# A change to a kernel

A Trainium2 kernel in Tile for eight cores. Each change is traced through the code before it is run; then its result is given, and at the end why.

## The inputs

From the reference program:

~~~python
kernel_name = 'mk_hybrid_d1_jaxref_r4_1ec242'
~~~

The reference program's inputs, by name, type and shape, before any split over the cores:

~~~text
L0_attn_a_x: bfloat16 [16, 512, 256]
L0_attn_a_w_qkv: bfloat16 [256, 768]
L0_attn_a_b_qkv: bfloat16 [768]
L0_attn_a_w_out: bfloat16 [256, 256]
L0_attn_a_b_out: bfloat16 [256]
L0_attn_b_Wq: bfloat16 [256, 512]
L0_attn_b_bq: bfloat16 [512]
L0_attn_b_Wk: bfloat16 [256, 512]
L0_attn_b_bk: bfloat16 [512]
L0_attn_b_Wv: bfloat16 [256, 512]
L0_attn_b_bv: bfloat16 [512]
L0_attn_b_Wg: bfloat16 [256, 512]
L0_attn_b_bg: bfloat16 [512]
L0_attn_b_Wo: bfloat16 [512, 256]
L0_attn_b_bo: bfloat16 [256]
L0_ffn_Wg: bfloat16 [16, 256]
L0_ffn_bias_corr: bfloat16 [16]
L0_ffn_W1: bfloat16 [16, 128, 256]
L0_ffn_W2: bfloat16 [16, 256, 128]
L0_ffn_Ws1: bfloat16 [256, 256]
L0_ffn_Ws2: bfloat16 [256, 256]
~~~

## The kernel

This version passes the check below.

~~~python
import concourse.bass as bass
import concourse.tile as tile
from concourse import mybir
BF = mybir.dt.bfloat16
F32 = mybir.dt.float32
ACTF = mybir.ActivationFunctionType
ALU = mybir.AluOpType
AX = mybir.AxisListType
NB = 2
S = 512
T = 4
D = 256
NH = 16
E = 16
EPS = 1e-5
LO = (0, 256, 640, 512)
GO = (0, 512, 1024, 896)
def input_shard_spec():
    return {"L0_attn_a_x": (("core_a", "core_b", "hbm"), None, None)}
class K:
    pass
def setup(tc, k, ins):
    nc = tc.nc
    c = k.const
    k.xin = c.tile([128, NB, T, D], BF, name="xin")
    wqkv = c.tile([128, 2, 768], BF, name="wqkv")
    xv = ins["L0_attn_a_x"].rearrange("b (t p) d -> b p t d", p=128)
    nc.sync.dma_start(out=k.xin[:, 0], in_=xv[0])
    nc.scalar.dma_start(out=wqkv[:], in_=ins["L0_attn_a_w_qkv"].rearrange("(k p) n -> p k n", p=128))
    nc.sync.dma_start(out=k.xin[:, 1], in_=xv[1])
    k.ident = c.tile([128, 128], BF, name="ident")
    nc.gpsimd.memset(k.ident[:], 0.0)
    nc.gpsimd.affine_select(
        out=k.ident[:], in_=k.ident[:], compare_op=ALU.not_equal, fill=1.0,
        base=0, pattern=[[-1, 128]], channel_multiplier=1,
    )
    k.mhalf = c.tile([128, T], F32, name="mhalf")
    nc.gpsimd.memset(k.mhalf[:], -0.5)
    k.band = c.tile([128, 192], BF, name="band")
    nc.gpsimd.memset(k.band[:], 1.0)
    nc.gpsimd.affine_select(
        out=k.band[:], in_=k.band[:], compare_op=ALU.is_ge, fill=0.0, base=0,
        pattern=[[1, 192]], channel_multiplier=-1,
    )
    nc.gpsimd.affine_select(
        out=k.band[:], in_=k.band[:], compare_op=ALU.is_ge, fill=0.0, base=64,
        pattern=[[-1, 192]], channel_multiplier=1,
    )
    k.band2 = c.tile([128, 320], BF, name="band2")
    nc.vector.tensor_copy(out=k.band2[:, 0:128], in_=k.band[:, 0:128])
    nc.vector.tensor_copy(out=k.band2[:, 128:320], in_=k.band[:])
    bqkv = ins["L0_attn_a_b_qkv"]
    qkb = c.tile([128, 8], BF, name="qkb")
    nc.vector.memset(qkb[:], 0.0)
    src = bqkv[0:512].rearrange("(qk t g d) -> g d (qk t)", qk=2, t=4, g=4)
    with nc.allow_non_contiguous_dma("small bias"):
        for g in range(4):
            nc.sync.dma_start(out=qkb[32 * g:32 * g + 16, :], in_=src[g])
    k.qkb = c.tile([128, 8], F32, name="qkbf")
    nc.vector.tensor_scalar(out=k.qkb[:, 0:4], in0=qkb[:, 0:4], scalar1=0.25, scalar2=None, op0=ALU.mult)
    nc.vector.tensor_copy(out=k.qkb[:, 4:8], in_=qkb[:, 4:8])
    k.wq = c.tile([128, 2, 512], BF, name="wqpad")
    k.wk = c.tile([128, 2, 512], BF, name="wkpad")
    for kk in range(2):
        for dst, o, sc in ((k.wk, 256, 1.0), (k.wq, 0, 0.25)):
            nc.vector.tensor_scalar(
                out=dst[:, kk].rearrange("p (h r d) -> p h r d", r=2, d=16),
                in0=wqkv[:, kk, o:o + 256].rearrange("p (h d) -> p h d", d=16).unsqueeze(2).to_broadcast([128, NH, 2, 16]),
                scalar1=sc, scalar2=None, op0=ALU.mult,
            )
    k.wv = wqkv
    k.va = [c.tile([128, T, NH, 17], BF, name=f"va{b}") for b in range(NB)]
    for b in range(NB):
        nc.vector.memset(k.va[b][:].rearrange("p t h d -> p (t h) d")[:, :, 16:17], 1.0)
    k.pt = [k.ov.tile([128, 4, 896], BF, name=f"ptl{n}", offset=n * 7168) for n in range(4)]
    for p in k.pt:
        for j in range(3):
            nc.vector.memset(p[:, :, LO[j] + 192:LO[j] + 256], 0.0)
    k.ptl = [[k.pt[(3 * b + g) % 4] for g in range(3)] for b in range(NB)]
def setup2(tc, k, ins):
    nc = tc.nc
    c = k.const
    bqkv = ins["L0_attn_a_b_qkv"]
    k.wout = c.tile([128, 2, D], BF, name="wout")
    nc.sync.dma_start(out=k.wout[:], in_=ins["L0_attn_a_w_out"].rearrange("(k p) n -> p k n", p=128))
    boutb = c.tile([128, D], BF, name="boutb")
    nc.sync.dma_start(out=boutb[:], in_=ins["L0_attn_a_b_out"].partition_broadcast(128))
    bvc = c.tile([128, 2], BF, name="bvc")
    with nc.allow_non_contiguous_dma("small bias"):
        nc.sync.dma_start(out=bvc[:], in_=bqkv[512:768].rearrange("(k p) -> p k", p=128))
    bvb = c.tile([128, 2, 128], BF, name="bvb")
    nc.vector.tensor_copy(out=bvb[:], in_=bvc[:].unsqueeze(2).to_broadcast([128, 2, 128]))
    ps = k.mm.tile([128, 512], F32, name="mmps", tag="mm")
    for kk in range(2):
        nc.tensor.matmul(ps[:, 0:D], lhsT=bvb[:, kk, :], rhs=k.wout[:, kk, :], start=kk == 0, stop=kk == 1)
    k.b1 = c.tile([128, D], F32, name="b1")
    nc.vector.tensor_tensor(out=k.b1[:], in0=ps[:, 0:D], in1=boutb[:], op=ALU.add)
    k.res = [k.resp.tile([128, T, D], F32, name=f"resA{b}", tag="x", bufs=5) for b in range(NB)]
    for b in range(NB):
        nc.gpsimd.tensor_tensor(
            out=k.res[b][:], in0=k.xin[:, b],
            in1=k.b1[:].unsqueeze(1).to_broadcast([128, T, D]), op=ALU.add,
        )
    yield
def setup_ffn(tc, k, ins):
    nc = tc.nc
    c = k.const
    w1n = k.ov.tile([128, 18, D], BF, name="w1n", offset=38912)
    nc.sync.dma_start(out=w1n[:, 0:16, :], in_=ins["L0_ffn_W1"].rearrange("e i h -> i e h"))
    nc.sync.dma_start(out=w1n[:, 16:18, :], in_=ins["L0_ffn_Ws1"].rearrange("(e i) h -> i e h", e=2))
    w2n = k.ov.tile([128, 18, 2, 128], BF, name="w2n", offset=38912 + 9216)
    for m in range(2):
        nc.sync.dma_start(
            out=w2n[:, 0:16, m, :],
            in_=ins["L0_ffn_W2"].rearrange("e (m p) i -> m p e i", p=128)[m],
        )
    for m in range(2):
        nc.sync.dma_start(
            out=w2n[:, 16:18, m, :],
            in_=ins["L0_ffn_Ws2"].rearrange("(m p) (e i) -> m p e i", p=128, e=2)[m],
        )
    wgn = k.stage.tile([16, D], BF, name="wgn")
    nc.sync.dma_start(out=wgn[:], in_=ins["L0_ffn_Wg"])
    ecb = c.tile([128, E], BF, name="ecb")
    nc.sync.dma_start(out=ecb[:], in_=ins["L0_ffn_bias_corr"].partition_broadcast(128))
    k.ecb = c.tile([128, E], F32, name="ecbf")
    nc.vector.tensor_copy(out=k.ecb[:], in_=ecb[:])
    k.wg = c.tile([128, 2, E], BF, name="wgT")
    ps = k.mm.tile([128, 1024], BF, name="mmps", tag="mm")
    for kk in range(2):
        nc.tensor.transpose(ps[:, kk * 16:(kk + 1) * 16], wgn[:, kk * 128:(kk + 1) * 128], k.ident[0:16, 0:16])
    nc.vector.tensor_copy(out=k.wg[:].rearrange("p k e -> p (k e)"), in_=ps[:, 0:32])
    k.w1 = c.tile([128, 18, 2, 128], BF, name="w1T")
    k.w2 = c.tile([128, 18, 2, 128], BF, name="w2T")
    n = 0
    order = [4, 0, 1, 2, 3]
    for g in order:
        e0, ne = g * 4, (4 if g < 4 else 2)
        for dst, src in ((k.w1, w1n), (k.w2, w2n)):
            ps = k.mm.tile([128, 8, 128], BF, name="mmps", tag="mm")
            for e in range(ne):
                for kk in range(2):
                    s = src[:, e0 + e, kk * 128:(kk + 1) * 128] if src is w1n else src[:, e0 + e, kk, :]
                    nc.tensor.transpose(ps[:, e * 2 + kk, :], s, k.ident[:])
            o = dst[:, e0:e0 + ne].rearrange("p e k i -> p (e k) i")
            if n % 2 == 0:
                nc.scalar.copy(out=o, in_=ps[:, 0:2 * ne])
            else:
                nc.vector.tensor_copy(out=o, in_=ps[:, 0:2 * ne])
            n += 1
            yield
    k.cwt = [c.tile([128, T, 128], BF, name=f"rcw{n}") for n in range(2)]
    k.ncw = 0
    for t in k.cwt:
        nc.gpsimd.memset(t[:], 0.0)
    k.lt = c.tile([128, 4, 4], F32, name="ltm")
    nc.gpsimd.memset(k.lt[:], 1.0)
    nc.gpsimd.affine_select(
        out=k.lt[:], in_=k.lt[:], compare_op=ALU.is_gt, fill=0.0, base=0,
        pattern=[[1, 4], [-1, 4]], channel_multiplier=0,
    )
def setup_b(tc, k, ins):
    nc = tc.nc
    c = k.const
    wn = {}
    for nm in ("Wq", "Wk", "Wv", "Wg"):
        pool = k.stage if nm in ("Wq", "Wk") else c
        wn[nm] = pool.tile([128, 2, 512], BF, name="b" + nm)
        nc.sync.dma_start(out=wn[nm][:], in_=ins["L0_attn_b_" + nm].rearrange("(k p) n -> p k n", p=128))
    k.bwv, k.bwg = wn["Wv"], wn["Wg"]
    k.bwo = c.tile([128, 4, D], BF, name="bWo")
    nc.sync.dma_start(out=k.bwo[:], in_=ins["L0_attn_b_Wo"].rearrange("(k p) n -> p k n", p=128))
    cols = k.stage.tile([128, 3, 4], BF, name="bcols")
    with nc.allow_non_contiguous_dma("small bias"):
        for n, nm in enumerate(("bq", "bk", "bg")):
            nc.sync.dma_start(out=cols[:, n, :], in_=ins["L0_attn_b_" + nm].rearrange("(d p) -> p d", p=128))
    k.bg = c.tile([128, 4], F32, name="bbg")
    nc.vector.tensor_scalar(out=k.bg[:], in0=cols[:, 2, :], scalar1=0.5, scalar2=None, op0=ALU.mult)
    k.bv = c.tile([128, 512], BF, name="bbv")
    nc.gpsimd.memset(k.bv[:], 0.0)
    nc.sync.dma_start(out=k.bv[0:1, :], in_=ins["L0_attn_b_bv"].rearrange("(o n) -> o n", o=1))
    bo = c.tile([128, D], BF, name="bbo")
    nc.sync.dma_start(out=bo[:], in_=ins["L0_attn_b_bo"].partition_broadcast(128))
    k.bo = bo
    wT = {}
    for nm in ("Wq", "Wk"):
        wT[nm] = k.stage.tile([128, 4, 2, 128], BF, name="T" + nm)
        ps = k.mm.tile([128, 8, 128], BF, name="mmps", tag="mm")
        for d in range(4):
            for kk in range(2):
                nc.tensor.transpose(ps[:, d * 2 + kk, :], wn[nm][:, kk, d * 128:(d + 1) * 128], k.ident[:])
        nc.scalar.copy(out=wT[nm][:].rearrange("p d k i -> p (d k) i"), in_=ps[:])
        yield
    k.M = c.tile([128, 2, D], BF, name="bM")
    for m in range(2):
        ps = k.mm.tile([128, 512], F32, name="mmps", tag="mm")
        for d in range(4):
            nc.tensor.matmul(
                ps[:, 0:D], lhsT=wT["Wq"][:, d, m, :], rhs=wT["Wk"][:, d].rearrange("p k i -> p (k i)"),
                start=d == 0, stop=d == 3,
            )
        nc.vector.tensor_copy(out=k.M[:, m, :], in_=ps[:, 0:D])
        yield
    k.u = c.tile([128, 2], F32, name="bu")
    k.w = c.tile([128, 2, 128], BF, name="bw")
    k.c0 = c.tile([128, 1], F32, name="bc0")
    bqb = k.stage.tile([128, 4, 128], BF, name="bqb")
    nc.vector.tensor_copy(out=bqb[:], in_=cols[:, 0, :].unsqueeze(2).to_broadcast([128, 4, 128]))
    for dst, nm, bcol in ((k.u, "Wk", 0), (k.w, "Wq", 1)):
        for m in range(2):
            ps = k.mm.tile([128, 512], F32, name="mmps", tag="mm")
            for d in range(4):
                nc.tensor.matmul(ps[:, 0:1], lhsT=wT[nm][:, d, m, :], rhs=cols[:, bcol, d:d + 1], start=d == 0, stop=d == 3)
            if nm == "Wk":
                nc.vector.tensor_copy(out=dst[:, m:m + 1], in_=ps[:, 0:1])
            else:
                nc.vector.tensor_copy(out=dst[:, m, :], in_=ps[:, 0:1].to_broadcast([128, 128]))
    ps = k.mm.tile([128, 512], F32, name="mmps", tag="mm")
    for d in range(4):
        nc.tensor.matmul(ps[:, 0:1], lhsT=bqb[:, d, :], rhs=cols[:, 1, d:d + 1], start=d == 0, stop=d == 3)
    nc.vector.tensor_copy(out=k.c0[:], in_=ps[:, 0:1])
    k.ones = c.tile([128, 128], BF, name="ones")
    nc.gpsimd.memset(k.ones[:], 1.0)
    k.row0 = c.tile([128, 128], BF, name="row0")
    nc.gpsimd.memset(k.row0[:], 0.0)
    nc.gpsimd.memset(k.row0[0:1, :], 1.0)
    k.cmask = c.tile([128, 128], BF, name="cmask")
    nc.gpsimd.memset(k.cmask[:], 0.0)
    nc.gpsimd.affine_select(
        out=k.cmask[:], in_=k.cmask[:], compare_op=ALU.is_ge, fill=-1e30, base=0,
        pattern=[[-1, 128]], channel_multiplier=1,
    )
def layernorm(tc, k, src, keep=False):
    nc = tc.nc
    st = k.small.tile([128, T, 6], F32, name="lnst")
    mv = k.small.tile([128, T, 2], F32, name="lnmv")
    for t in range(T):
        nc.vector.bn_stats(out=st[:, t, :], in_=src[:, t, :])
        nc.vector.bn_aggr(out=mv[:, t, :], in_=st[:, t, :])
    ve = k.small.tile([128, T], F32, name="lnve")
    nc.gpsimd.tensor_scalar(out=ve[:], in0=mv[:, :, 1], scalar1=EPS, scalar2=None, op0=ALU.add)
    rs = k.small.tile([128, T], F32, name="lnrs")
    nc.gpsimd.tensor_tensor(out=rs[:], in0=ve[:], in1=k.mhalf[:], op=ALU.pow)
    h = k.act.tile([128, T, D], BF, name="h")
    ps = k.mm.tile([128, 2, 512], BF, name="mmps", tag="mm")
    for t in range(T):
        nc.vector.tensor_scalar(
            out=h[:, t, :], in0=src[:, t, :], scalar1=mv[:, t, 0:1], scalar2=rs[:, t:t + 1],
            op0=ALU.subtract, op1=ALU.mult,
        )
        for kk in range(2):
            nc.tensor.transpose(ps[:, kk, t * 128:(t + 1) * 128], h[:, t, kk * 128:(kk + 1) * 128], k.ident[:])
    hT = k.act.tile([128, 2, 512], BF, name="hT")
    nc.scalar.copy(out=hT[:], in_=ps[:])
    return h, hT
def attn_a(tc, k, b):
    nc = tc.nc
    _, hT = layernorm(tc, k, k.xin[:, b])
    yield
    qT = k.act.tile([128, 4, 512], BF, name="qT", tag="a4b")
    kT = k.act.tile([128, 4, 512], BF, name="kT", tag="a4a")
    va = k.va[b]
    for t2 in range(2):
        ps = k.mm.tile([128, 2, D], F32, name="mmps", tag="mm")
        for t in range(2):
            for kk in range(2):
                tt = t2 * 2 + t
                nc.tensor.matmul(
                    ps[:, t, :], lhsT=hT[:, kk, tt * 128:(tt + 1) * 128], rhs=k.wv[:, kk, 512:768],
                    start=kk == 0, stop=kk == 1,
                )
        nc.vector.tensor_copy(
            out=va[:, 2 * t2:2 * t2 + 2, :, 0:16], in_=ps[:].rearrange("p t (h d) -> p t h d", d=16)
        )
    yield
    for hg in range(4):
        for dst, w, n in ((kT, k.wk, 4), (qT, k.wq, 0)):
            ps = k.mm.tile([128, 512], F32, name="mmps", tag="mm")
            for kk in range(2):
                nc.tensor.matmul(
                    ps[:], lhsT=w[:, kk, hg * 128:(hg + 1) * 128], rhs=hT[:, kk, :], start=kk == 0, stop=kk == 1
                )
            bias = k.qkb[:, n + hg:n + hg + 1]
            if n:
                nc.vector.tensor_scalar(out=dst[:, hg, :], in0=ps[:], scalar1=bias, scalar2=None, op0=ALU.add)
            else:
                nc.scalar.activation(out=dst[:, hg, :], in_=ps[:], func=ACTF.Identity, bias=bias)
        yield
    ptg = k.ov.tile([128, 4, 1280], BF, name=f"ptg{b}", offset=28672)
    for hg in range(4):
        packs = (((0, 512, 0),), ((1, 384, 0), (3, 128, 384)), ((2, 256, 0),)) if hg == 0 else (
            ((0, 192, 0), (1, 192, 192)), ((2, 192, 128), (3, 128, 0)))
        dst = ptg if hg == 0 else k.ptl[b][hg - 1]
        for pack in packs:
            w = pack[-1][1] + pack[-1][2]
            for hp in range(2):
                ps2 = [k.mm.tile([128, 512], F32, name="mmps", tag="mm") for _ in range(2)]
                for j, n, o in pack:
                    for hh in range(2):
                        g = hp * 2 + hh
                        r = slice(32 * g, 32 * g + 16)
                        nc.tensor.matmul(
                            ps2[hh][:, o:o + n], lhsT=kT[r, hg, j * 128:(j + 1) * 128],
                            rhs=qT[r, hg, j * 128:j * 128 + n], start=True, stop=True,
                            tile_position=(32 * g, 0),
                        )
                for hh in range(2):
                    g, ps = hp * 2 + hh, ps2[hh]
                    if hg == 0:
                        o0 = GO[pack[0][0]]
                        nc.scalar.activation(out=dst[:, g, o0:o0 + w], in_=ps[:, 0:w], func=ACTF.Exp)
                    elif pack[0][0] == 0:
                        nc.scalar.activation(
                            out=dst[:, g, 0:512].rearrange("p (j n) -> p j n", j=2)[:, :, 0:192],
                            in_=ps[:, 0:384].rearrange("p (j n) -> p j n", j=2), func=ACTF.Exp,
                        )
                    else:
                        nc.scalar.activation(out=dst[:, g, 512:832], in_=ps[:, 0:320], func=ACTF.Exp)
                yield
            if hg == 0:
                for j, n, o in pack:
                    v = dst[:, :, GO[j]:GO[j] + 128]
                    nc.gpsimd.affine_select(
                        out=v, in_=v, compare_op=ALU.is_ge, fill=0.0, base=0,
                        pattern=[[0, 4], [1, 128]], channel_multiplier=-1,
                    )
            elif pack[0][0] == 0:
                for g2 in range(2):
                    v = dst[:, 2 * g2:2 * g2 + 2, 0:512].rearrange("p h (j n) -> p h j n", j=2)[:, :, :, 0:192]
                    nc.vector.tensor_tensor(
                        out=v, in0=v, in1=k.band[:].unsqueeze(1).unsqueeze(1).to_broadcast([128, 2, 2, 192]), op=ALU.mult
                    )
            else:
                v = dst[:, :, 512:832]
                nc.gpsimd.tensor_tensor(
                    out=v, in0=v, in1=k.band2[:].unsqueeze(1).to_broadcast([128, 4, 320]), op=ALU.mult
                )
            yield
    cx = k.act.tile([128, T, D], BF, name="cx", tag="a2x")
    cps = k.mm.tile([128, 2, 512], BF, name="mmps", tag="mm")
    for i in range(T):
        ps = k.mm.tile([128, 512], F32, name="mmps", tag="mm")
        for h in range(NH):
            hg, g = divmod(h, 4)
            if hg == 0:
                blocks = [(ptg[:, g, GO[j] + (i - j) * 128:GO[j] + (i - j + 1) * 128], j) for j in range(i + 1)]
            else:
                p = k.ptl[b][hg - 1]
                blocks = [(p[:, g, LO[i]:LO[i] + 128], i)]
                if i:
                    blocks.append((p[:, g, LO[i - 1] + 128:LO[i - 1] + 256], i - 1))
            for n, (lhs, j) in enumerate(blocks):
                nc.tensor.matmul(
                    ps[:, h * 17:(h + 1) * 17], lhsT=lhs, rhs=va[:, j, h, :],
                    start=n == 0, stop=n == len(blocks) - 1,
                )
        pv = ps[:, 0:272].rearrange("p (h d) -> p h d", d=17)
        rl = k.small.tile([128, NH, 1], F32, name="rl")
        nc.vector.reciprocal(out=rl[:], in_=pv[:, :, 16:17])
        nc.vector.tensor_tensor(
            out=cx[:, i, :].rearrange("p (h d) -> p h d", d=16), in0=pv[:, :, 0:16],
            in1=rl[:].to_broadcast([128, NH, 16]), op=ALU.mult,
        )
        for kk in range(2):
            nc.tensor.transpose(cps[:, kk, i * 128:(i + 1) * 128], cx[:, i, kk * 128:(kk + 1) * 128], k.ident[:])
        yield
    cT = k.act.tile([128, 2, 512], BF, name="cT", tag="a2y")
    nc.scalar.copy(out=cT[:], in_=cps[:])
    x1 = k.resp.tile([128, T, D], F32, name="x1", tag="x", bufs=5)
    for t2 in range(2):
        ps = k.mm.tile([128, 2, D], F32, name="mmps", tag="mm")
        for t in range(2):
            tt = t2 * 2 + t
            for kk in range(2):
                nc.tensor.matmul(
                    ps[:, t, :], lhsT=cT[:, kk, tt * 128:(tt + 1) * 128], rhs=k.wout[:, kk, :],
                    start=kk == 0, stop=kk == 1,
                )
        nc.vector.tensor_tensor(
            out=x1[:, 2 * t2:2 * t2 + 2, :], in0=ps[:], in1=k.res[b][:, 2 * t2:2 * t2 + 2, :], op=ALU.add
        )
    return x1
def router(tc, k, hT):
    nc = tc.nc
    v = nc.vector
    sm = k.small
    ps = k.mm.tile([128, 512], F32, name="mmps", tag="mm")
    for t in range(T):
        for kk in range(2):
            nc.tensor.matmul(
                ps[:, t * E:(t + 1) * E], lhsT=hT[:, kk, t * 128:(t + 1) * 128], rhs=k.wg[:, kk, :],
                start=kk == 0, stop=kk == 1,
            )
    s = sm.tile([128, T, E], F32, name="rs")
    nc.scalar.activation(out=s[:].rearrange("p t e -> p (t e)"), in_=ps[:, 0:T * E], func=ACTF.Exp, scale=-1.0)
    v.tensor_scalar(out=s[:], in0=s[:], scalar1=1.0, scalar2=None, op0=ALU.add)
    v.reciprocal(out=s[:], in_=s[:])
    c = sm.tile([128, T, E], F32, name="rc")
    v.tensor_tensor(out=c[:], in0=s[:], in1=k.ecb[:].unsqueeze(1).to_broadcast([128, T, E]), op=ALU.add)
    c4 = c[:].rearrange("p t (g x) -> p (t g) x", x=4)
    hl = sm.tile([128, 2, T * 4, 2], F32, name="rhl")
    v.tensor_tensor(out=hl[:, 0], in0=c4[:, :, 0:2], in1=c4[:, :, 2:4], op=ALU.max)
    v.tensor_tensor(out=hl[:, 1], in0=c4[:, :, 0:2], in1=c4[:, :, 2:4], op=ALU.min)
    t1 = sm.tile([128, 3, T * 4], F32, name="rt1")
    v.tensor_tensor(out=t1[:, 0], in0=hl[:, 0, :, 0], in1=hl[:, 0, :, 1], op=ALU.min)
    v.tensor_tensor(out=t1[:, 1:3], in0=hl[:, :, :, 0], in1=hl[:, :, :, 1], op=ALU.max)
    v.tensor_tensor(out=t1[:, 0], in0=t1[:, 0], in1=t1[:, 2], op=ALU.max)
    gs = sm.tile([128, T, 4], F32, name="rgs")
    v.tensor_tensor(out=gs[:].rearrange("p t g -> p (t g)"), in0=t1[:, 0], in1=t1[:, 1], op=ALU.add)
    ga = gs[:].unsqueeze(3).to_broadcast([128, T, 4, 4])
    gb = gs[:].unsqueeze(2).to_broadcast([128, T, 4, 4])
    gt = sm.tile([128, T, 4, 4], F32, name="rgt")
    eq = sm.tile([128, T, 4, 4], F32, name="req")
    v.tensor_tensor(out=gt[:], in0=gb, in1=ga, op=ALU.is_gt)
    v.tensor_tensor(out=eq[:], in0=gb, in1=ga, op=ALU.is_equal)
    v.tensor_tensor(out=eq[:], in0=eq[:], in1=k.lt[:].unsqueeze(1).to_broadcast([128, T, 4, 4]), op=ALU.mult)
    v.tensor_tensor(out=gt[:], in0=gt[:], in1=eq[:], op=ALU.add)
    gm = sm.tile([128, T * 4], F32, name="rgm")
    v.tensor_reduce(out=gm[:], in_=gt[:].rearrange("p t a b -> p (t a) b"), axis=AX.X, op=ALU.add)
    v.tensor_scalar(out=gm[:], in0=gm[:], scalar1=1.5, scalar2=None, op0=ALU.is_lt)
    arr = sm.tile([128, T, 20], F32, name="rarr")
    v.memset(arr[:, :, 16:20], -3e38)
    v.tensor_tensor(
        out=arr[:, :, 0:16].rearrange("p t (g x) -> p t g x", x=4),
        in0=c[:].rearrange("p t (g x) -> p t g x", x=4),
        in1=gm[:].rearrange("p (t g) -> p t g", g=4).unsqueeze(3).to_broadcast([128, T, 4, 4]), op=ALU.mult,
    )
    m8 = sm.tile([128, T, 8], F32, name="rm8")
    for t in range(T):
        v.max(out=m8[:, t, :], in_=arr[:, t, 0:16])
    v.memset(m8[:, :, 4:8], -3e38)
    rp = sm.tile([128, T, 20], F32, name="rrp")
    for t in range(T):
        v.match_replace(out=rp[:, t, :], in_to_replace=m8[:, t, :], in_values=arr[:, t, :], imm_value=1e30)
    w = sm.tile([128, T, E], F32, name="rw")
    v.scalar_tensor_tensor(out=w[:], in0=rp[:, :, 0:16], scalar=1e29, in1=s[:], op0=ALU.is_ge, op1=ALU.mult)
    sw = sm.tile([128, T], F32, name="rsw")
    v.tensor_reduce(out=sw[:], in_=w[:], axis=AX.X, op=ALU.add)
    v.tensor_scalar(out=sw[:], in0=sw[:], scalar1=1e-20, scalar2=None, op0=ALU.add)
    v.reciprocal(out=sw[:], in_=sw[:])
    cw = k.cwt[k.ncw % 2]
    k.ncw += 1
    v.scalar_tensor_tensor(
        out=cw[:, :, 0:E], in0=w[:], scalar=2.5, in1=sw[:].unsqueeze(2).to_broadcast([128, T, E]), op0=ALU.mult, op1=ALU.mult
    )
    pt = k.mm.tile([128, 512], BF, name="mmps", tag="mm")
    for t in range(T):
        nc.tensor.transpose(pt[:, t * 128:(t + 1) * 128], cw[:, t, :], k.ident[:])
    cwT = sm.tile([16, 512], BF, name="rcwT")
    v.tensor_copy(out=cwT[:], in_=pt[0:16, :])
    dr = k.dram.tile([16, 512], BF, name="cwd")
    nc.sync.dma_start(out=dr[:], in_=cwT[:])
    out = []
    for q in range(2):
        cwb = k.ov.tile([128, 8, 512], BF, name="cwb", tag="cwb", bufs=3, offset=38912)
        nc.sync.dma_start(
            out=cwb[:].rearrange("p e t -> p (e t)"),
            in_=dr[8 * q:8 * q + 8, :].rearrange("e t -> (e t)").partition_broadcast(128),
        )
        out.append(cwb)
    return out
def ffn_pre(tc, k, x):
    h, hT = layernorm(tc, k, x[:])
    yield
    return hT, router(tc, k, hT)
def ffn(tc, k, x, pre, out_dt=F32):
    nc = tc.nc
    hT, cwb = pre
    acc = [k.accp.tile([128, 2, D], F32, name="accps", tag="acc") for _ in range(2)]
    order = [8] + list(range(8))
    for n, ep in enumerate(order):
        r = k.hid.tile([128, 2, 512], BF, name="hr")
        for e in range(2):
            ps = k.fh.tile([128, 512], F32, name="fhps", tag="fh")
            for kk in range(2):
                nc.tensor.matmul(
                    ps[:], lhsT=k.w1[:, ep * 2 + e, kk, :], rhs=hT[:, kk, :], start=kk == 0, stop=kk == 1
                )
            nc.scalar.activation(out=r[:, e], in_=ps[:], func=ACTF.Relu)
        hd = k.hid.tile([128, 2, 512], BF, name="hd")
        if ep == 8:
            nc.vector.tensor_tensor(out=hd[:], in0=r[:], in1=r[:], op=ALU.mult)
        else:
            e0 = 2 * (ep % 4)
            nc.vector.tensor_tensor(out=hd[:], in0=r[:], in1=cwb[ep // 4][:, e0:e0 + 2, :], op=ALU.mult)
            nc.vector.tensor_tensor(out=hd[:], in0=hd[:], in1=r[:], op=ALU.mult)
        for t in range(T):
            for e in range(2):
                nc.tensor.matmul(
                    acc[t // 2][:, t % 2, :], lhsT=hd[:, e, t * 128:(t + 1) * 128],
                    rhs=k.w2[:, ep * 2 + e].rearrange("p m h -> p (m h)"),
                    start=(n == 0 and e == 0 and t % 2 == 0), stop=(n == 8 and e == 1),
                    skip_group_check=True,
                )
        yield
    y = k.resp.tile([128, T, D], out_dt, name="xf", tag="x" if out_dt == F32 else "xo", bufs=5 if out_dt == F32 else 2)
    for t2 in range(2):
        sl = slice(2 * t2, 2 * t2 + 2)
        nc.vector.tensor_tensor(out=y[:, sl, :], in0=acc[t2][:], in1=x[:, sl, :], op=ALU.add)
    return y
def attn_b(tc, k, b, x):
    nc = tc.nc
    h, hT = layernorm(tc, k, x[:])
    yield
    xb = k.resp.tile([128, T, D], F32, name="xb", tag="x", bufs=5)
    nc.gpsimd.tensor_tensor(out=xb[:], in0=x[:], in1=k.bo[:].unsqueeze(1).to_broadcast([128, T, D]), op=ALU.add)
    qp = k.act.tile([128, 2, 512], BF, name="qp", tag="a2x")
    for m in range(2):
        ps = k.mm.tile([128, 512], F32, name="mmps", tag="mm")
        for kk in range(2):
            nc.tensor.matmul(ps[:], lhsT=k.M[:, kk, m * 128:(m + 1) * 128], rhs=hT[:, kk, :], start=kk == 0, stop=kk == 1)
        nc.scalar.activation(out=qp[:, m, :], in_=ps[:], func=ACTF.Identity, bias=k.u[:, m:m + 1])
    yield
    ps = k.mm.tile([128, 512], F32, name="mmps", tag="mm")
    for kk in range(2):
        nc.tensor.matmul(ps[:], lhsT=k.w[:, kk, :], rhs=hT[:, kk, :], start=kk == 0, stop=kk == 1)
    rT = k.act.tile([128, 512], BF, name="brT")
    nc.vector.tensor_scalar(out=rT[:], in0=ps[:], scalar1=k.c0[:], scalar2=None, op0=ALU.add)
    at = k.ov.tile([128, 4, 512], BF, name=f"bat{b}", offset=28672 + 4096 * b)
    ps = k.mm.tile([128, 4, 128], F32, name="mmps", tag="mm")
    nc.tensor.matmul(ps[:], lhsT=k.ident[:], rhs=k.cmask[:].unsqueeze(1).to_broadcast([128, 4, 128]),
                     start=True, stop=False, skip_group_check=True)
    for i in range(T):
        sl = slice(i * 128, (i + 1) * 128)
        for kk in range(2):
            nc.tensor.matmul(ps[:, i, :], lhsT=qp[:, kk, sl], rhs=hT[:, kk, sl], start=False, stop=kk == 1, skip_group_check=True)
    nm = k.small.tile([128, T], F32, name="bnm")
    nc.vector.tensor_reduce(out=nm[:], in_=ps[:], axis=AX.X, op=ALU.max)
    sc = 512 ** -0.5
    nc.vector.tensor_scalar(out=nm[:], in0=nm[:], scalar1=-sc, scalar2=None, op0=ALU.mult)
    pe = k.act.tile([128, T, 128], BF, name="bpe")
    sm = k.small.tile([128, T], F32, name="bsm")
    for i in range(T):
        nc.scalar.activation(out=pe[:, i, :], in_=ps[:, i, :], func=ACTF.Exp, bias=nm[:, i:i + 1], scale=sc, accum_out=sm[:, i:i + 1])
    nc.vector.reciprocal(out=sm[:], in_=sm[:])
    nc.vector.tensor_tensor(out=pe[:], in0=pe[:], in1=sm[:].unsqueeze(2).to_broadcast([128, T, 128]), op=ALU.mult)
    pt = k.mm.tile([128, 4, 128], BF, name="mmps", tag="mm")
    for i in range(T):
        nc.tensor.transpose(pt[:, i, :], pe[:, i, :], k.ident[:])
    for i in range(T):
        nc.vector.tensor_copy(out=at[:, i, i * 128:(i + 1) * 128], in_=pt[:, i, :])
    yield
    for pack in (((0, 0), (2, 384)), ((1, 0),)):
        ps = k.mm.tile([128, 512], F32, name="mmps", tag="mm")
        for n, (j, o) in enumerate(pack):
            w = 512 - 128 * (j + 1)
            q = slice(128 * (j + 1), 512)
            for kk in range(2):
                nc.tensor.matmul(ps[:, o:o + w], lhsT=hT[:, kk, j * 128:(j + 1) * 128], rhs=qp[:, kk, q],
                                 start=kk == 0, stop=False)
            nc.tensor.matmul(ps[:, o:o + w], lhsT=k.row0[:], rhs=rT[:, q], start=False, stop=True)
        for j, o in pack:
            w = 512 - 128 * (j + 1)
            nc.vector.tensor_copy(out=at[:, j, 128 * (j + 1):512], in_=ps[:, o:o + w])
        yield
    g = k.act.tile([128, 2, 512], BF, name="bgT", tag="a2y")
    for m in range(2):
        ps = k.mm.tile([128, 512], F32, name="mmps", tag="mm")
        for j in range(T):
            nc.tensor.matmul(ps[:, j * 128:512], lhsT=h[:, j, m * 128:(m + 1) * 128], rhs=at[:, j, j * 128:512],
                             start=j == 0, stop=j == T - 1, skip_group_check=True)
        nc.scalar.mul(out=g[:, m, :], in_=ps[:], mul=0.5)
        yield
    ps = k.mm.tile([128, 512], F32, name="mmps", tag="mm")
    for j in range(T):
        nc.tensor.matmul(ps[:, j * 128:512], lhsT=k.ones[:], rhs=at[:, j, j * 128:512],
                         start=j == 0, stop=j == T - 1, skip_group_check=True)
    rsum = k.act.tile([128, 512], BF, name="brs")
    nc.scalar.mul(out=rsum[:], in_=ps[:], mul=0.5)
    th = k.act.tile([128, 4, 512], BF, name="bth", tag="a4a")
    oT = k.act.tile([128, 4, 512], BF, name="boT", tag="a4b")
    for d in range(4):
        ds = slice(d * 128, (d + 1) * 128)
        ps = k.mm.tile([128, 512], F32, name="mmps", tag="mm")
        for kk in range(2):
            nc.tensor.matmul(ps[:], lhsT=k.bwg[:, kk, ds], rhs=hT[:, kk, :], start=kk == 0, stop=kk == 1)
        nc.scalar.activation(out=th[:, d, :], in_=ps[:], func=ACTF.Tanh, bias=k.bg[:, d:d + 1], scale=0.5)
        ps = k.mm.tile([128, 512], F32, name="mmps", tag="mm")
        for kk in range(2):
            nc.tensor.matmul(ps[:], lhsT=k.bwv[:, kk, ds], rhs=g[:, kk, :], start=kk == 0, stop=False)
        nc.tensor.matmul(ps[:], lhsT=k.bv[:, ds], rhs=rsum[:], start=False, stop=True)
        nc.vector.scalar_tensor_tensor(out=oT[:, d, :], in0=th[:, d, :], scalar=1.0, in1=ps[:], op0=ALU.add, op1=ALU.mult)
        yield
    x3 = k.resp.tile([128, T, D], F32, name="x3", tag="x", bufs=5)
    for t2 in range(2):
        ps = k.mm.tile([128, 2, D], F32, name="mmps", tag="mm")
        for t in range(2):
            tt = 2 * t2 + t
            for d in range(4):
                nc.tensor.matmul(ps[:, t, :], lhsT=oT[:, d, tt * 128:(tt + 1) * 128], rhs=k.bwo[:, d, :], start=d == 0, stop=d == 3)
        sl = slice(2 * t2, 2 * t2 + 2)
        nc.vector.tensor_tensor(out=x3[:, sl, :], in0=ps[:], in1=xb[:, sl, :], op=ALU.add)
        yield
    return x3
def gather(tc, k, b, y, out):
    nc = tc.nc
    every = k.ov.tile([128, 8, T * D], BF, name=f"every{b}", offset=16384 * b)
    with tc.collective(replica_groups=[list(range(8))], shared_outs=[every[:]], sems=1) as cc:
        (recv,) = cc.sems
        cc.remote_dma_broadcast_einops(
            every[:], y[:].rearrange("p t d -> p (t d)"), remote_sem=recv, repeat="R p f -> S p R f"
        )
        cc.wait_inc(recv, 16, acquire=[every[:]])
    for r in range(8):
        q = nc.sync if r % 2 == 0 else nc.scalar
        q.dma_start(
            out=out[2 * r + b].rearrange("(t p) d -> p t d", p=128),
            in_=every[:, r, :].rearrange("p (t d) -> p t d", d=D),
        )
class Job:
    def __init__(self, gen, steps):
        self.gen, self.steps, self.n, self.done, self.out = gen, steps, 0, False, None
    def step(self, n=1):
        for _ in range(n):
            if self.done:
                return
            try:
                next(self.gen)
                self.n += 1
            except StopIteration as e:
                self.done, self.out = True, e.value
    def finish(self):
        while not self.done:
            self.step()
        return self.out
def weave(*jobs):
    while not all(j.done for j in jobs):
        min((j for j in jobs if not j.done), key=lambda j: j.n / j.steps).step()
def kernel(tc, ins, outs):
    nc = tc.nc
    ins = {n: t[tuple(slice(None) for _ in t.shape)] for n, t in ins.items()}
    k = K()
    from contextlib import ExitStack
    with ExitStack() as es:
        P = lambda **a: es.enter_context(tc.tile_pool(**a))
        k.const = P(name="const", bufs=1)
        k.ov = P(name="ov", bufs=1)
        k.stage = P(name="stage", bufs=1)
        k.act = P(name="act", bufs=2)
        k.small = P(name="small", bufs=2)
        k.resp = P(name="resp", bufs=2)
        k.hid = P(name="hid", bufs=3)
        k.dram = P(name="dramp", bufs=2, space=bass.MemoryType.DRAM)
        k.mm = P(name="mm", bufs=4, space=bass.MemoryType.PSUM)
        k.fh = P(name="fh", bufs=2, space=bass.MemoryType.PSUM)
        k.accp = P(name="accp", bufs=2, space=bass.MemoryType.PSUM)
        NA, NF, NBS = 38, 10, 16
        setup(tc, k, ins)
        a0 = Job(attn_a(tc, k, 0), NA)
        a0.step()
        weave(Job(setup2(tc, k, ins), 1))
        a0.step()
        weave(a0, Job(setup_ffn(tc, k, ins), 22))
        x0 = a0.out
        p0 = Job(ffn_pre(tc, k, x0), 2)
        a1 = Job(attn_a(tc, k, 1), NA)
        p0.step()
        a1.step(6)
        p0.finish()
        f0 = Job(ffn(tc, k, x0, p0.out), NF)
        weave(a1, f0, Job(setup_b(tc, k, ins), 6))
        x0, x1 = f0.out, a1.out
        b0 = Job(attn_b(tc, k, 0, x0), NBS)
        p1 = Job(ffn_pre(tc, k, x1), 2)
        p1.step()
        b0.step()
        p1.finish()
        f1 = Job(ffn(tc, k, x1, p1.out), NF)
        weave(b0, f1)
        x0, x1 = b0.out, f1.out
        b1 = Job(attn_b(tc, k, 1, x1), NBS)
        p0 = Job(ffn_pre(tc, k, x0), 2)
        p0.step()
        b1.step()
        p0.finish()
        g0 = Job(ffn(tc, k, x0, p0.out, BF), NF)
        weave(b1, g0)
        x1 = b1.out
        p1 = Job(ffn_pre(tc, k, x1), 2)
        p1.finish()
        gather(tc, k, 0, g0.out, outs[0])
        g1 = Job(ffn(tc, k, x1, p1.out, BF), NF)
        gather(tc, k, 1, g1.finish(), outs[0])
~~~

## The check

Each version is built for the chip and then run in the instruction-level simulator with its race detector on. The run must end, and the outputs must be finite and agree with the reference within bounds. A version can fail by a data race, a semaphore race, a deadlock, NaN or inf, wrong values, a read of memory that it has not written, or a refusal by the build. The simulator fills memory that was never written with NaN and refuses most reads of bytes that still belong to an earlier tile. Tile gives a tile its slot at its first write; tiles of one tag take their slots in the order in which the code first writes them, while other ready work may be reordered; a deadlock over slots is found when the kernel is built.

## Change 1, to the kernel above

~~~diff
--- before.py
+++ after.py
@@ -15,6 +15,9 @@
 EPS = 1e-5
 LO = (0, 256, 640, 512)
 GO = (0, 512, 1024, 896)
+CWE = 4
+CWB = 6
+LAG = 4
 def input_shard_spec():
     return {"L0_attn_a_x": (("core_a", "core_b", "hbm"), None, None)}
 class K:
@@ -237,10 +240,8 @@
     for t in range(T):
         nc.vector.bn_stats(out=st[:, t, :], in_=src[:, t, :])
         nc.vector.bn_aggr(out=mv[:, t, :], in_=st[:, t, :])
-    ve = k.small.tile([128, T], F32, name="lnve")
-    nc.gpsimd.tensor_scalar(out=ve[:], in0=mv[:, :, 1], scalar1=EPS, scalar2=None, op0=ALU.add)
     rs = k.small.tile([128, T], F32, name="lnrs")
-    nc.gpsimd.tensor_tensor(out=rs[:], in0=ve[:], in1=k.mhalf[:], op=ALU.pow)
+    nc.gpsimd.scalar_tensor_tensor(out=rs[:], in0=mv[:, :, 1], scalar=EPS, in1=k.mhalf[:], op0=ALU.add, op1=ALU.pow)
     h = k.act.tile([128, T, D], BF, name="h")
     ps = k.mm.tile([128, 2, 512], BF, name="mmps", tag="mm")
     for t in range(T):
@@ -451,25 +452,30 @@
     dr = k.dram.tile([16, 512], BF, name="cwd")
     nc.sync.dma_start(out=dr[:], in_=cwT[:])
     out = []
-    for q in range(2):
-        cwb = k.ov.tile([128, 8, 512], BF, name="cwb", tag="cwb", bufs=3, offset=38912)
+    for q in range(E // CWE):
+        cwb = k.ov.tile([128, CWE, 512], BF, name="cwb", tag="cwb", bufs=CWB, offset=38912)
         nc.sync.dma_start(
             out=cwb[:].rearrange("p e t -> p (e t)"),
-            in_=dr[8 * q:8 * q + 8, :].rearrange("e t -> (e t)").partition_broadcast(128),
+            in_=dr[CWE * q:CWE * (q + 1), :].rearrange("e t -> (e t)").partition_broadcast(128),
         )
         out.append(cwb)
     return out
 def ffn_pre(tc, k, x):
-    h, hT = layernorm(tc, k, x[:])
+    with tc.high_priority():
+        h, hT = layernorm(tc, k, x[:])
     yield
-    return hT, router(tc, k, hT)
+    with tc.high_priority():
+        r = router(tc, k, hT)
+    return hT, r
 def ffn(tc, k, x, pre, out_dt=F32):
     nc = tc.nc
     hT, cwb = pre
     acc = [k.accp.tile([128, 2, D], F32, name="accps", tag="acc") for _ in range(2)]
     order = [8] + list(range(8))
-    for n, ep in enumerate(order):
-        r = k.hid.tile([128, 2, 512], BF, name="hr")
+    hid = {}
+    def up(n):
+        ep = order[n]
+        r = hid[n] = k.hid.tile([128, 2, 512], BF, name="hr")
         for e in range(2):
             ps = k.fh.tile([128, 512], F32, name="fhps", tag="fh")
             for kk in range(2):
@@ -477,21 +483,26 @@
                     ps[:], lhsT=k.w1[:, ep * 2 + e, kk, :], rhs=hT[:, kk, :], start=kk == 0, stop=kk == 1
                 )
             nc.scalar.activation(out=r[:, e], in_=ps[:], func=ACTF.Relu)
-        hd = k.hid.tile([128, 2, 512], BF, name="hd")
-        if ep == 8:
-            nc.vector.tensor_tensor(out=hd[:], in0=r[:], in1=r[:], op=ALU.mult)
-        else:
-            e0 = 2 * (ep % 4)
-            nc.vector.tensor_tensor(out=hd[:], in0=r[:], in1=cwb[ep // 4][:, e0:e0 + 2, :], op=ALU.mult)
-            nc.vector.tensor_tensor(out=hd[:], in0=hd[:], in1=r[:], op=ALU.mult)
+        eng = nc.gpsimd if n % 3 == 2 else nc.vector
+        eng.tensor_tensor(out=r[:], in0=r[:], in1=r[:], op=ALU.mult)
+    def down(n):
+        ep, r = order[n], hid[n]
+        if ep != 8:
+            q, e0 = divmod(2 * ep, CWE)
+            nc.vector.tensor_tensor(out=r[:], in0=r[:], in1=cwb[q][:, e0:e0 + 2, :], op=ALU.mult)
         for t in range(T):
             for e in range(2):
                 nc.tensor.matmul(
-                    acc[t // 2][:, t % 2, :], lhsT=hd[:, e, t * 128:(t + 1) * 128],
+                    acc[t // 2][:, t % 2, :], lhsT=r[:, e, t * 128:(t + 1) * 128],
                     rhs=k.w2[:, ep * 2 + e].rearrange("p m h -> p (m h)"),
                     start=(n == 0 and e == 0 and t % 2 == 0), stop=(n == 8 and e == 1),
                     skip_group_check=True,
                 )
+    for n in range(9 + LAG):
+        if n < 9:
+            up(n)
+        if n >= LAG:
+            down(n - LAG)
         yield
     y = k.resp.tile([128, T, D], out_dt, name="xf", tag="x" if out_dt == F32 else "xo", bufs=5 if out_dt == F32 else 2)
     for t2 in range(2):
@@ -639,7 +650,7 @@
         k.act = P(name="act", bufs=2)
         k.small = P(name="small", bufs=2)
         k.resp = P(name="resp", bufs=2)
-        k.hid = P(name="hid", bufs=3)
+        k.hid = P(name="hid", bufs=8)
         k.dram = P(name="dramp", bufs=2, space=bass.MemoryType.DRAM)
         k.mm = P(name="mm", bufs=4, space=bass.MemoryType.PSUM)
         k.fh = P(name="fh", bufs=2, space=bass.MemoryType.PSUM)
~~~

### Trace

1. The hunks, in order.
 - Constants `CWE = 4`, `CWB = 6`, `LAG = 4`.
 - `layernorm`: `lnve` and two GpSimd instructions become one `nc.gpsimd.scalar_tensor_tensor` into `lnrs`.
 - `router`: two `cwb` tiles of [128, 8, 512] in 3 slots become four of [128, 4, 512] in 6 slots, same offset 38912.
 - `ffn_pre`: both halves sit inside `tc.high_priority()`.
 - `ffn`: tag `hd` goes; `hr` is squared in place, every third time on GpSimd, and scaled in place; the down matmuls trail by 4 trips.
 - `k.hid` goes from 3 to 8 bufs.

2. Arithmetic of the fused layer norm. The old pair gave `ve = var + EPS`, then `ve ** -0.5`. The new line has `op0=ALU.add` with `scalar=EPS`, then `op1=ALU.pow` with `in1=k.mhalf[:]`. The router's use `scalar=1e29, in1=s[:], op0=ALU.is_ge, op1=ALU.mult` fixes the form as (in0 op0 scalar) op1 in1. The result is therefore (var + 1e-5) ** -0.5. Shapes: `mv[:, :, 1]` is [128, 4], `mhalf` is [128, T] = [128, 4], `rs` is [128, 4]. `mhalf` is written by `memset(k.mhalf[:], -0.5)` in `setup`. The value is right.

3. Is that operand set legal on GpSimd? All three tensors are fp32 in SBUF, so the Trainium skill's ban on GpSimd touching PSUM is not met. `pow` and an immediate add already ran on this engine separately, but that does not prove the combined opcode is accepted there. The Trainium skill does not say which engines take it. No printed line shows a refusal; this stays as residual doubt.

4. `cwb` indexing. `E // CWE` = 4, so q = 0..3 read DRAM rows 0:4, 4:8, 8:12, 12:16 of `dr`, [16, 512]. Each destination is 4·512 = 2048 elements, matching 4·512 from the source. In `down`, `divmod(2 * ep, 4)` gives ep 0 → (0, 0), ep 1 → (0, 2), ep 4 → (2, 0), ep 7 → (3, 2). The slice `e0:e0 + 2` stays within 4. Experts 2·ep and 2·ep+1 sit at rows 4q+e0 and the next, which agrees with `k.w1[:, ep * 2 + e]`. ep 8 is skipped, as the shared expert was before.

5. `cwb` bytes and slots. Old: 3 × 8192 = 24576; new: 6 × 4096 = 24576. Both span 38912..63488, the same overlay on `w1n`/`w2n` as before. The first router uses four slots. The second needs the remaining two and two released by `f0`'s `down`. `p1` is created after `weave(a1, f0, ...)` has emitted all of `f0`, so the releasing readers precede the new writes in code. The same holds for `f1` before the next `p0`, and `g0` before the last `p1`. No cycle there.

6. Trips of `ffn`. `for n in range(13)`: n=0 does `up(0)` only; n=4 does `up(4)` then `down(0)`; n=8 does `up(8)`, `down(4)`; n=12 does `down(8)` only. Every index is within 0..8, and `hid[n]` is set before each `down(n)` reads it. The five tiles n-4..n are live at once, against 8 slots. `up(8)` is the ninth tile and reuses the slot of tile 0, whose last reader `down(0)` was emitted at n=4. The next call's tile 0 takes the slot of tile 1, read by `down(1)` at n=5. `hr` cannot wedge.

7. Values in `r`. `activation(... Relu)` fills both halves, then `r*r`, then times `cwb`. The old order was (r·cw)·r; both give r²·cw with two bf16 roundings, so the result differs only by rounding. n=2, 5, 8 square on GpSimd; in-place, same-index SBUF operands. Could the later VectorE multiply read before GpSimd lands? The tile accesses are a traced read after write, and Tile puts the semaphore in. The two engines' port lock costs time only.

8. Accumulators. Does delaying `down` disturb the flags? `down(0)` is still the first, with `start` true only at e=0 and t%2==0. At t=0 it clears the bank; t=1 without start finds clear bits and overwrites, as the Trainium skill's PSUM page describes for a start only on the first matmul in a bank. Each [128, 2, 256] fp32 tile is exactly 2048 bytes, one bank. `down(8)` carries `stop` and comes last. The residual add follows. PSUM count stays 4 + 2 + 2 = 8 banks.

9. `NF` is still 10 while `ffn` now yields 13 times. `weave` uses `j.n / j.steps` only as a pace, and runs until all are done, so every step is emitted. `ffn` uses no `mm` tile, so the relative order of `mm` tiles from `a1` and `setup_b` is unchanged. The "x" tag may see `xf` and an attention output in another order. First five tiles: `resA0`, `resA1`, a0's `x1`, then `xf` and a1's `x1`, no reuse. Later, `weave(b0, f1)` needs `x3` and `xf` after `xb`, with `resA0`'s slot for `xb` and those of `resA1` and the first `x1` already released. Either order fits.

10. Does `tc.high_priority()` open a slot cycle? Each `with` closes before the `yield` or the return, so no other job's lines inherit it. `p1`'s layer norm needs `x1` from `a1`, and its `mm`, `h`, `hT` tiles are first written after earlier ones of their tags in code order. `hT` has two slots: p1's and b0's take the ones that `f0` and `a1` leave. A high-priority `cwb` DMA waiting on `f0` holds back only work that `f0` does not need. The cycle does not form.

11. Space, in bytes per partition with 32-byte rounding.
 - const: 50880 (including `w1T` and `w2T` 18432, `va` 4352, `xin` 4096, `wqkv` 3072, `wq`/`wk` 4096, `Wv`/`Wg`/`Wo` 6144).
 - ov: 63488. stage: 512 + 4·2048 + 32 + 1024 = 9760.
 - act: 2 × (2048·4 + 4096·2 + 1024·3) = 38912.
 - small, without `lnve`: 2 × 3968 = 7936.
 - resp: 5·4096 + 2·2048 = 24576. hid: 8·2048 = 16384.
 The total is 211936. The Trainium skill gives about 208 KiB usable, leaving about 900 bytes. The old total was about 207904. It fits, narrowly; a hidden reserve of over 1 KiB would break it, and none is printed.

12. Forecast. Indices, flags, slots and values close. The riskiest new access is the in-place rewrite of `r` across ScalarE, GpSimd, VectorE and TensorE with the tile held for four trips; the semaphores that Tile puts in order the accesses, and `bufs=8` covers the five live tiles. What remains is a build refusal, from the fused GpSimd opcode or the margin of about 900 bytes, neither shown by a line. A pass is expected.

Verdict before the run: it passes the check (chance of passing: 77 in 100).

### Result

The version was refused by the build.

~~~text
ValueError: I-191: Engine Pool is invalid for TensorScalarPtr instruction. Must be DVE. A scalar_tensor_tensor runs only on the Vector engine (DVE), and the compiler refuses the program. Use nc.vector.scalar_tensor_tensor
~~~

## Trying a fix

Step 3 left open the GpSimd legality that I-191 denies: `layernorm`'s fused `scalar_tensor_tensor` is the named TensorScalarPtr, sent to Pool, and must be DVE. No other GpSimd line uses it. Splitting keeps GpSimd, whose separate add and pow passed before; DVE running pow is unproven. In place, `lnve` stays gone.

~~~diff
--- before.py
+++ after.py
@@ -242,5 +242,6 @@
         nc.vector.bn_aggr(out=mv[:, t, :], in_=st[:, t, :])
     rs = k.small.tile([128, T], F32, name="lnrs")
-    nc.gpsimd.scalar_tensor_tensor(out=rs[:], in0=mv[:, :, 1], scalar=EPS, in1=k.mhalf[:], op0=ALU.add, op1=ALU.pow)
+    nc.gpsimd.tensor_scalar(out=rs[:], in0=mv[:, :, 1], scalar1=EPS, scalar2=None, op0=ALU.add)
+    nc.gpsimd.tensor_tensor(out=rs[:], in0=rs[:], in1=k.mhalf[:], op=ALU.pow)
     h = k.act.tile([128, T, D], BF, name="h")
     ps = k.mm.tile([128, 2, 512], BF, name="mmps", tag="mm")
~~~

Both GpSimd forms passed in the unchanged kernel, and the value is again (var + 1e-5) ** -0.5. Tile orders the in-place pow after the add. No tile is added, so the margin of step 11, about 900 bytes, stands. What remains is a fault that the early refusal hid: space, or a slot cycle from `tc.high_priority()` and the six `cwb` slots. The counts in code order show neither. Chance of passing: 86 in 100.

The patched version passed the check.

The pass confirms that the build takes both GpSimd instructions, the second in place on `rs`, and that space and slots close; the patched version was not run on a chip. The patch cures the fault: the refused instruction is gone and the value is the same. It gives up the fusion, one instruction for two, and keeps the removal of `lnve`. No other printed place needs mending.

## Why change 1 failed

The deciding rule comes from the build's message: "A scalar_tensor_tensor runs only on the Vector engine (DVE)". Only the pairing of opcode and engine was wrong. Before the change, `layernorm` kept the add and the `pow` in two GpSimd instructions, `tensor_scalar` and `tensor_tensor`, forms that the build accepts there.

The build refuses the version, so no program exists.

The trace in hindsight. Step 3 went wrong in how it closed. It asked the right question, observed that separate `pow` and add "already ran on this engine" without proving the combined opcode, and then let it rest: "No printed line shows a refusal; this stays as residual doubt." Step 12 then forecast a pass, treating the lack of a printed refusal as weak evidence of legality.

The printed code held a warning, though not the rule itself: the three `scalar_tensor_tensor` calls that the change leaves alone, two in `router` through `v = nc.vector` and one in `attn_b`, are all on the Vector engine. Step 2 quoted one of them for its operand order and did not read off its engine.

The other doubt of step 12, space, recounts to 211936 bytes, as step 11 said. The patched version adds no tile, so its total is the same, and it builds.

To carry over. When a change fuses two GpSimd instructions into a `scalar_tensor_tensor`, check the fused opcode against the engine and not only the operands: by the build's message it belongs to the Vector engine alone, whatever its parts may run on.
